# A change to a kernel

A Trainium2 kernel in raw Bass for eight cores. Each change is traced through the code before it is run; then its result is given, and at the end why.

## The inputs

From the reference program:

~~~python
kernel_name = 'mk_vit_tower_cls_d1_tok_img1024_r4_9a590f'
~~~

The reference program's inputs, by name, type and shape, before any split over the cores:

~~~text
x: float32 [16, 512, 256, 4]
cls_tok: float32 [1, 1, 256]
L0_tok_weight: float32 [256, 4]
L0_tok_weighted_sum: float32 [256, 256]
L0_attn_W_kv_down: float32 [256, 128]
L0_attn_W_k_up: float32 [128, 256]
L0_attn_W_v_up: float32 [128, 256]
L0_attn_W_q: float32 [256, 256]
L0_attn_W_q_rope: float32 [256, 32]
L0_attn_W_k_rope: float32 [128, 32]
L0_attn_W_o: float32 [256, 256]
L0_ffn_w_up: float32 [1024, 256]
L0_ffn_w_down: float32 [256, 1024]
~~~

## The kernel

This version passes the check below. Parts that the changes do not touch are left out, as marked.

~~~python
from contextlib import ExitStack
import concourse.bass as bass
from concourse import mybir
F32 = mybir.dt.float32
F32R = mybir.dt.float32r
BF16 = mybir.dt.bfloat16
ALU = mybir.AluOpType
ACT = mybir.ActivationFunctionType
AX_X = mybir.AxisListType.X
P = 128
LN_EPS = 1e-5
RMS_EPS = 1e-8
MASKED = -1e30
def constant_layout(head_count, tokens):
    widths = {"identity": P, "ones": P, "head_of": 2 * head_count, "causal": P, "fold": 64, "select": 2,
              "powers": 8, "rope": tokens}
    at, first = {}, 0
    for name, width in widths.items():
        at[name] = (first, width)
        first += width
    return at, first
def vit_tower_kernel(nc, x, cls_tok, tok_sum, tok_weight, w_kv_down, w_k_up, w_v_up, w_q,
                     w_q_rope, w_k_rope, w_o, w_ffn_up, w_ffn_down, constants, out):
    B, _, PAIRS, KT, PT = x.shape
    T = PAIRS * PT
    D = cls_tok.shape[2]
    DIN = tok_weight.shape[0]
    DC = w_kv_down.shape[1]
    DR = w_q_rope.shape[1]
    FF = w_ffn_up.shape[1]
    H = 16
    HD = D // H
    TT = T // P
    FT = D // P
    GT = FF // P
    HALF = DR // 2
    GH = 4
    NG = H // GH
    HT = H // FT
    SCALE = float(HD + DR) ** -0.5
    CONTENT = 3 * HD
    ROWS = CONTENT + DR
    CROSS = 2 * DR + 2
    LAG = 4
    VW = HD + 1
    OW = 32
    RING = 2
    G_RING = 4
    WARM = 60
    at, n_const = constant_layout(H, T)
    XU = KT // 2
    GU = GT // 2
    ABS_STEPS = 4
    TERNARY_WIDTH = FF // 2
    TERNARY_STEPS = FT * FF // TERNARY_WIDTH
    WEIGHTS = 2
    S_AT = {0: (0, 3 * P), 2: (0, 0), 3: (1, 0), 1: (2, 0)}
    PT_AT = {0: (0, 0), 1: (1, 0), 3: (1, 3 * P), 2: (2, 0)}
    DIAGONAL = ((0, 1), (3, 2))
    S_ORDER = (2, 0, 3, 1)
    PT_UNITS = (512, 512, 256)
    PW = sum(PT_UNITS)
    P_RING = GH + 1
    ctx = ExitStack()
    with ctx:
        def sb(name, shape, dt=F32):
            return ctx.enter_context(nc.sbuf_tensor(name, shape, dt))
        def sem(name):
            return ctx.enter_context(nc.semaphore(name))
        bank = [ctx.enter_context(nc.psum_tensor(f"bank{n}", [P, 512], F32)) for n in range(8)]
        const = sb("const", [P, n_const])
        def table(name):
            first, width = at[name]
            return const[:, first:first + width]
        ident = table("identity")
        ones = table("ones")
        powers = table("powers").rearrange("p (k i) -> p k i", k=2)
        ident_b = sb("ident_b", [P, P], BF16)
        causal_b = sb("causal_b", [P, P], BF16)
        tok_hi = sb("tok_hi", [P, KT, D], F32R)
        tok_lo = sb("tok_lo", [P, KT, D], F32R)
        widths = {"kv_down": FT * DC, "k_up": D, "v_up": D, "q": FT * D, "o": FT * D,
                  "rot_q": FT * P, "rot_k": P}
        w_at, n_w = {}, 0
        for name, width in widths.items():
            w_at[name] = n_w
            n_w += width
        w_hi = sb("w_hi", [P, n_w], F32R)
        w_lo = sb("w_lo", [P, n_w], F32R)
        up_T = sb("up_T", [P, FT, FF], F32R)
        down_T = sb("down_T", [P, GT, D], F32R)
        k0_both = sb("k0_both", [P, FT, 2, H], F32R)
        k0_rope = sb("k0_rope", [P, H])
        v0_all = sb("v0_all", [P, D])
        def weight(half, name, tile, width, first, count):
            a = w_at[name] + tile * width + first
            return half[:, a:a + count]
        x_in = sb("x_in", [P, XU, 2, PT])
        xT_hi = sb("xT_hi", [P, RING, T], F32R)
        xT_lo = sb("xT_lo", [P, RING, T], F32R)
        xT_halves = (xT_hi, xT_lo)
        h = sb("h", [P, B, TT, D])
        xn = sb("xn", [P, TT, D])
        xn_next = sb("xn_next", [P, TT, D])
        fT_hi = sb("fT_hi", [P, FT, T], F32R)
        fT_lo = sb("fT_lo", [P, FT, T], F32R)
        kept = tok_lo[:, :, :].rearrange("p k n -> p (k n)").rearrange("p (c f n) -> p c f n", c=2, n=T)
        ffn_in = [(kept[:, 0], kept[:, 1]), (fT_hi, fT_lo)]
        latent = sb("latent", [P, 2, T], F32R)
        cT_hi, cT_lo = latent[:, 0, :], latent[:, 1, :]
        qk = sb("qk", [P, 2, 2, FT, T], F32R)
        q_stack = sb("q_stack", [P, 2 * GH, T], F32R)
        k_stack = sb("k_stack", [P, 2 * GH, T], F32R)
        prod = sb("prod", [P, T])
        rope = sb("rope", [2 * DR, 2, T], F32R)
        free_rows = tok_hi[:, :, :].rearrange("p k n -> p (k n)").rearrange("p (s n) -> p s n", n=T)
        q_cross = [sb("q_cross", [P, 2, T], F32R), free_rows[:, 0:2, :]]
        k_cross = [sb("k_cross", [P, 2, T], F32R), free_rows[:, 2:4, :]]
        v = sb("v", [P, 2, TT, H * VW + OW - VW])
        below_width = WEIGHTS * TERNARY_WIDTH // 4
        probs_room = sb("probs_room", [P, P_RING * PW + below_width])
        probs_T = probs_room[:, 0:P_RING * PW].rearrange("p (s n) -> p s n", n=PW)
        oT = sb("oT", [P, NG, T])
        g_first = P_RING * PW - 2 * RING * T
        g_sq = probs_room[:, g_first:g_first + RING * T].rearrange("p (s n) -> p s n", n=T)
        g_sb = probs_room[:, g_first + RING * T:g_first + 2 * RING * T].rearrange("p (s n) -> p s n", n=T)
        late_x = probs_room[:, KT * D:KT * D + XU * T].rearrange("p (u j n) -> p u j n", u=XU, j=2)
        g_halves = qk[:, :, :, :, :].rearrange("p w a t n -> p (w a t) n")
        g_hi = g_halves[:, 0:G_RING, :]
        g_lo = g_halves[:, G_RING:2 * G_RING, :]
        g_acc = prod
        stats = sb("stats", [P, TT, 6])
        moments = sb("moments", [P, TT, 2])
        stats_next = sb("stats_next", [P, TT, 6])
        moments_next = sb("moments_next", [P, TT, 2])
        col = sb("col", [P, 2, TT])
        base = sb("base", [P, 2, TT])
        root = sb("root", [P, 2, TT])
        base_next = sb("base_next", [P, 1, TT])
        root_next = sb("root_next", [P, 1, TT])
        neg_s0 = sb("neg_s0", [P, 2, TT, H])
        row_max = sb("row_max", [P, 2, TT])
        shift = sb("shift", [P, TT, H], F32R)
        p0 = sb("p0", [P, TT, H])
        denom = sb("denom", [P, TT, H])
        recip = sb("recip", [P, TT, H])
        o_flat = oT[:, :, :].rearrange("p g n -> p (g n)")
        sum_T = o_flat[:, 0:FT * D].rearrange("p (t n) -> p t n", n=D)
        weight_all = o_flat[:, FT * D:FT * D + DIN * D].rearrange("p (d n) -> p d n", n=D)
        tok_prod = probs_room[:, 0:KT * D].rearrange("p (k n) -> p k n", n=D)
        x_flat = x_in[:, :, :, :].rearrange("p u k n -> p (u k n)")
        assert FT * FF == GT * D == XU * T
        p0_v0 = x_flat[:, 0:TT * D].rearrange("p (i n) -> p i n", n=D)
        up_flat = up_T[:, :, :].rearrange("p t n -> p (t n)")
        down_flat = down_T[:, :, :].rearrange("p t n -> p (t n)")
        below = probs_room[:, P_RING * PW:].bitcast(mybir.dt.uint8).rearrange("p (s n) -> p s n", s=2)
        w_raw = v[:, :, :, :].rearrange("p b i n -> p (b i n)")[:, 0:n_w]
        row = sb("row", [1, 2, D])
        cls_x = sb("cls_x", [P, FT, 2], F32R)
        cls_g = sb("cls_g", [P, 2, GT], F32R)
        w_rope_raw = g_sb[:, 0, 0:FT * DR].rearrange("p (t n) -> p t n", n=DR)
        w_rope_k_raw = g_sb[:, 1, 0:DR]
        k_rope_twice = g_sq[:, 0, 0:P]
        warm = g_sq[:, 1, 0:P // 2].bitcast(BF16)
        tiny = table("causal")[:, 0:64]
        abs_sums = tiny[:, 16:16 + WEIGHTS * ABS_STEPS]
        small = table("causal")[:, 64:P]
        cls_base, cls_root, base_ffn, root_ffn, col_ffn = (
            small[:, n * 2 * TT:(n + 1) * 2 * TT].rearrange("p (k i) -> p k i", k=2) for n in range(5))
        cls_stats, cls_moments, cls_scale = small[0:1, 40:46], small[0:1, 46:48], small[0:1, 48:49]
        scratch = nc.dram_tensor("qk_scratch", [B, 2, FT, 3, P, T], F32, kind="Internal").ap()
        s_tok_in = sem("token_weights_loaded")
        s_const = sem("constants_loaded")
        s_rope_table = sem("rope_table_loaded")
        s_cls_in = sem("cls_token_loaded")
        s_rope_weights = sem("rotary_weights_loaded")
        s_weights = sem("attention_weights_loaded")
        s_ffn_in = sem("ffn_weights_loaded")
        s_x = [sem(f"x_place{n}_loaded") for n in range(XU)]
        s_late_x = [sem(f"late_x_place{n}_loaded") for n in range(XU)]
        s_stored = sem("rows_stored")
        s_tok_prod = [sem("tok_product_ready"), sem("tok_product_ready_on_pool")]
        s_tok_hi = sem("tok_hi_ready")
        s_tok_lo = sem("tok_lo_ready")
        s_weight_raw = sem("rotary_weights_ready")
        s_weight_hi = sem("weight_hi_ready")
        s_weight_lo = sem("weight_lo_ready")
        s_tables = sem("mask_tables_ready")
        s_select = sem("select_rows_ready")
        s_warm = sem("warm_up_operand_ready")
        s_ones = sem("value_ones_ready")
        s_abs = sem("abs_sums_ready")
        s_below = sem("below_bound_ready")
        s_bounds = sem("ternary_bounds_ready")
        s_ternary = sem("ternary_step")
        s_cls = sem("cls_operand_ready")
        s_cls_gelu = sem("cls_gelu_ready")
        s_cls_row = sem("cls_row_ready")
        filled = [sem(f"bank{n}_filled") for n in range(8)]
        drained = [sem(f"bank{n}_drained") for n in range(8)]
        s_xT_hi = sem("xT_hi_ready")
        s_xT_lo = sem("xT_lo_ready")
        s_tok_used = sem("xT_used")
        s_xn_a = sem("normed_tokens_ready")
        s_xn_b = sem("normed_attention_ready")
        s_fT_hi = sem("fT_hi_ready")
        s_half = sem("proj_hi_ready")
        s_scratch = [sem(f"scratch{t}_written") for t in range(FT)]
        s_stack = [sem(f"stack_pair{n}_loaded") for n in range(GH)]
        s_cross = sem("cross_rows_loaded")
        s_shift = sem("shift_ready")
        s_masked = sem("probabilities_masked")
        s_pv = sem("values_summed")
        s_p0_in = sem("p0_exponent_ready")
        s_p0 = sem("p0_ready")
        s_p0v0 = sem("p0_v0_ready")
        s_g_split = sem("g_split_ready")
        s_g_sum = sem("g_squares_summed")
        s_g_sq = sem("g_squares_ready")
        s_down = sem("down_used")
        s_out = sem("out_rows_ready")
        s_base = sem("power_base_ready")
        s_root = sem("power_ready")
        s_base_next = sem("next_power_base_ready")
        s_root_next = sem("next_power_ready")
        s_dve = sem("vector_step")
        HALVES = ((0, 0), (1, 0), (0, 1))
        w_half = (w_hi, w_lo)
        out_tiles = out[:, 1:T + 1, :].rearrange("b (i p) n -> b p i n", p=P)
        N_WEIGHTS = 5
        rope_first = at["rope"][0]
        assert B == 2
        SLOTS = 3 * H
        F_CHUNKS, B_CHUNKS, G_CHUNKS = PAIRS * XU + 13 + TT, 2 + 4, PAIRS * GU + 3
        W_CHUNKS, C_CHUNKS, U_CHUNKS, T_CHUNKS = 4, 7, WEIGHTS * (ABS_STEPS + TERNARY_STEPS + 2), 5
        def slots_of(**fillers):
            slots = [""] * (SLOTS + 3 * (LAG + 1))
            for which, at_slots in fillers.items():
                for slot in at_slots:
                    slots[slot] += which
            return slots
        SCHEDULE_0 = "ffcffcffwcffccwfnfnwwfcfnfcfffffffnfnffnffn"
        N_SLOTS = [2, 2, 6, 7, 9, 12, 18, 21, 25, 27, 29, 29, 32, 35, 37, 39, 41, 42]
        U_SLOTS = [[13, 14, 16, 17, 19, 20, 21, 24, 25, 28, 37, 38, 40, 41, 43, 44, 46, 47], [6, 13]]
        B_SLOTS = [[15, 18, 21, 27, 38, 41], [15, 23, 25, 33, 45, 50]]
        SCHEDULE_3 = "tgDgtdgDgdggdDtgdgDdgDgdteDeegeeeteeeee"
        parts = [
            {"front": 0, "schedule": SCHEDULE_0},
            {"attend": 0, "front": 1, "schedule": slots_of(n=N_SLOTS, u=U_SLOTS[0])},
            {"attend": 1, "back": 0, "schedule": slots_of(u=U_SLOTS[1], b=B_SLOTS[0], B=B_SLOTS[1])},
            {"back": 1, "schedule": SCHEDULE_3},
        ]
        text = "".join("".join(part["schedule"]) for part in parts)
        for which, chunks in (("f", F_CHUNKS), ("n", F_CHUNKS), ("b", B_CHUNKS), ("B", B_CHUNKS),
                              ("d", B_CHUNKS), ("D", B_CHUNKS),
                              ("g", G_CHUNKS), ("e", G_CHUNKS), ("w", W_CHUNKS), ("c", C_CHUNKS),
                              ("u", U_CHUNKS), ("t", T_CHUNKS)):
            assert text.count(which) == chunks, which
        EARLY = SCHEDULE_0.count("n")
        na = [sum("attend" in q for q in parts[:k]) for k in range(len(parts) + 1)]
        nf = [sum("front" in q for q in parts[:k]) for k in range(len(parts) + 1)]
        bank_of, fill_of, read_of, before = {}, {}, {}, {}
        fills, reads = [0] * 8, [0] * 8
        def place(unit, n, own_fill=True):
            bank_of[unit], before[unit] = n, reads[n]
            fills[n] += own_fill
            reads[n] += 1
            fill_of[unit], read_of[unit] = fills[n], reads[n]
        SCORES, PROBS, FILLERS, ANY = (0, 1, 6), (2, 3), (4, 5), (0, 1, 2, 3, 4, 5)
        turn = dict.fromkeys((SCORES, PROBS, FILLERS, ANY), 0)
        def place_in_turn(unit, banks):
            place(unit, banks[turn[banks] % len(banks)])
            turn[banks] += 1
        beside_attention = [False]
        def place_filler(unit):
            place_in_turn(unit, FILLERS if beside_attention[0] else ANY)
        def place_half(unit, p):
            if beside_attention[0]:
                place_in_turn(unit, FILLERS)
            else:
                place(unit, 6 + p)
        stack_load, loads = {}, [0] * GH
        def place_stack(k, j):
            loads[j % GH] += (2 if j >= GH else 4) * 16
            stack_load[(k, j)] = loads[j % GH]
        raises, raised = {}, [0]
        def place_raise(*norm):
            raised[0] += 1
            raises[norm] = raised[0]
        counts = {}
        def count_up(semaphore, *unit):
            counts[semaphore] = counts.get(semaphore, 0) + 1
            counts[(semaphore,) + unit] = counts[semaphore]
        def place_back(k, p):
            for i in (2 * p, 2 * p + 1):
                place_filler(("oTok", k, i))
                count_up("p0_v0", k, i)
                count_up("rows", "attended", k, i)
                yield
            place_filler(("fT1", k, p))
            count_up("features", "fT1", k, p)
            yield
            place_filler(("y", k, p))
            place_raise("norm", k, p)
            yield
            for i in (2 * p, 2 * p + 1):
                count_up("rows", "normed", k, i)
            yield
            place_filler(("fT2", k, p))
            count_up("features", "fT2", k, p)
            yield
        def place_ffn(image):
            for m in range(G_CHUNKS):
                if m < PAIRS * GU:
                    place_filler(("g", image, *divmod(m, GU)))
                if m == PAIRS * GU + 1:
                    place_filler(("ss", image, 1))
                    place_raise("ss", image, 1)
                if 2 <= m < PAIRS * GU + 2 and (m - 2) % GU == 0:
                    place_half(("d", image, (m - 2) // GU), (m - 2) // GU)
                if m == GU + 1:
                    place_filler(("ss", image, 0))
                    place_raise("ss", image, 0)
                yield
        def place_front(k):
            for n in range(PAIRS * XU + 1):
                if n and (n - 1) % XU == 0:
                    place_half(("h", k, (n - 1) // XU), (n - 1) // XU)
                yield
            place_filler(("fT0", k, 0))
            count_up("features", "fT0", k, 0)
            yield
            yield
            place_filler(("fT0", k, 1))
            count_up("features", "fT0", k, 1)
            yield
            for unit in (("c", k), ("q", k, 0), ("rot", k), ("k", k, 0), ("rope", k), ("q", k, 1),
                         ("k", k, 1), ("v", k, 0), ("v", k, 1), ("s0", k)):
                place_filler(unit)
                yield
            for _ in range(TT - 1):
                yield
        def place_weights():
            for _ in range(W_CHUNKS):
                yield
        def place_cls():
            yield
            place_raise("cls", 0)
            yield
            for n in range(2):
                place_filler(("cls", n))
                yield
            yield
            for n in range(2, 4):
                place_filler(("cls", n))
                yield
        def place_ternary():
            for w in range(WEIGHTS):
                for n in range(ABS_STEPS + TERNARY_STEPS + 2):
                    if n == ABS_STEPS:
                        place_filler(("total", w))
                    yield
        def place_row():
            place_raise("cls", 1)
            yield
            for n in range(4, 8):
                place_filler(("cls", n))
                if n == 6:
                    place_raise("cls", 2)
                yield
        attended = [k for k, part in enumerate(parts) if "attend" in part]
        def head_at(step):
            if 0 <= step < H * len(attended):
                return attended[step // H], step % H
        def pair_at(step):
            if step % 2 == 1 and head_at(step - 2):
                k, hd = head_at(step - 2)
                return k, hd // 2
        def steps_of(k):
            first = H * attended.index(k)
            return range(first, first + H + (LAG + 1) * (k == attended[-1]))
        def place_attention():
            for step in range(H * len(attended) + LAG):
                head = head_at(step - LAG)
                if head_at(step):
                    place_in_turn(("s", *head_at(step), 0), SCORES)
                if head:
                    place_in_turn(("sT", *head, 0), PROBS)
                if pair_at(step):
                    place_in_turn(("m", *pair_at(step)), SCORES)
                if head_at(step):
                    place_in_turn(("s", *head_at(step), 1), SCORES)
                if head:
                    place_in_turn(("sT", *head, 1), PROBS)
                if head_at(step):
                    place_in_turn(("s", *head_at(step), 2), SCORES)
                if head:
                    place_in_turn(("sT", *head, 2), PROBS)
        fillers = {"f": place_front(0), "n": place_front(1), "b": place_back(2, 0), "B": place_back(2, 1),
                   "d": place_back(3, 0), "D": place_back(3, 1),
                   "g": place_ffn(0), "e": place_ffn(1), "w": place_weights(), "c": place_cls(),
                   "u": place_ternary(), "t": place_row()}
        for k, part in enumerate(parts):
            if k == attended[0]:
                place_attention()
            beside_attention[0] = "attend" in part
            if "attend" in part:
                for g in range(NG):
                    place(("o", k, g), 7, own_fill=False)
                for j in range(GH, H // 2):
                    place_stack(k, j)
            for which in "".join(part["schedule"]):
                next(fillers[which])
            if "front" in part:
                for j in range(GH):
                    place_stack(k + 1, j)
        def full(*unit):
            return filled[bank_of[unit]], fill_of[unit]
        def read(*unit):
            return drained[bank_of[unit]], read_of[unit]
        def of(*unit):
            return bank[bank_of[unit]]
        def weight_part(n):
            return slice(n * n_w // W_CHUNKS, (n + 1) * n_w // W_CHUNKS)
        def ternary_part(n):
            return slice(n * TERNARY_WIDTH, (n + 1) * TERNARY_WIDTH)
        def tokens_done(k, u):
            p, n = divmod(u, XU)
            if n == XU - 1:
                return full("h", k, p)
            return s_tok_used, (PAIRS * nf[k] + p) * (XU - 1) + n + 1
        def down_done(u):
            (image, p), n = divmod(u // GU, PAIRS), u % GU
            if n == GU - 1:
                return full("d", image, p)
            return s_down, (PAIRS * image + p) * (GU - 1) + n + 1
        def squares_summed(u):
            pair, n = divmod(u, GU)
            return s_g_sum, pair * (GU - 1) + max(n, 1)
        def summed_by_pool(image, p):
            return GU - 1 if (image, p) == (B - 1, PAIRS - 1) else GU
        def run_parts(attend, front, back, ffn, weights, cls, ternary, cls_row):
            fillers = {"f": front(0, 0), "n": front(1, 1), "b": back(2, 0, 0), "B": back(2, 0, 1),
                       "d": back(3, 1, 0), "D": back(3, 1, 1), "g": ffn(0),
                       "e": ffn(1), "w": weights(), "c": cls(), "u": ternary(), "t": cls_row()}
            for k, part in enumerate(parts):
                def slots(part=part, k=k):
                    for slot in range(3 * len(steps_of(k))):
                        for which in part["schedule"][slot]:
                            next(fillers[which])
                        yield
                if "attend" in part:
                    s = slots()
                    attend(k, part["attend"], lambda s=s: next(s))
                    for _ in s:
                        pass
                else:
                    for which in part["schedule"]:
                        next(fillers[which])
        def ring_of(k):
            return 2 * RING if k == 0 else RING
        def xT(half, k, u):
            n = u % ring_of(k)
            return xT_halves[half][:, n, :] if n < RING else (q_stack, k_stack)[half][:, GH + n, :]
        def x_unit(k, u):
            return (late_x if k == 0 and u >= XU else x_in)[:, u % XU]
        def x_loaded(k, u):
            if k == 0:
                return (s_late_x if u >= XU else s_x)[u % XU], 16
            return s_x[u % XU], 16 * (2 + u // XU)
        def low_of_x(k, u):
            def unit(half):
                return xT(half, k, u).rearrange("p (j n) -> p j n", j=2)
            return unit(1), x_unit(k, u), unit(0).bitcast(F32)
        with nc.Block() as block:
            @block.sync
            def _(sp):
                def load_x(image, u):
                    p, n = divmod(u, XU)
                    sp.dma_start(x_unit(image, u), x[image, :, p, 2 * n:2 * n + 2, :]
                                 ).then_inc(x_loaded(image, u)[0], 16)
                def x_used(image, u):
                    sp.wait_ge(s_xT_lo, PAIRS * XU * image + u + 1)
                def write_scratch(image, w, t):
                    hi_rows, lo_row = ((0, 3, 2), 1) if w == 0 else ((0, 2, 1), 2)
                    sp.dma_start(
                        scratch[image, w, t, hi_rows[0]:hi_rows[1]:hi_rows[2]].rearrange("r p n -> p r n"),
                        qk[:, w, 0, t, :].bitcast(F32).unsqueeze(1).broadcast_to([P, 2, T])
                        ).then_inc(s_scratch[t], 16)
                    sp.dma_start(scratch[image, w, t, lo_row],
                                 qk[:, w, 1, t, :].bitcast(F32)).then_inc(s_scratch[t], 16)
                def load_stack(image, j):
                    t, first = divmod(2 * j, HT)
                    slot = 2 * (j % GH)
                    for w, stack in ((0, q_stack), (1, k_stack)):
                        rows = scratch[image, w, t].rearrange("r p n -> (r p) n") \
                            .rearrange("(rows j) n -> rows j n", j=HT)
                        sp.dma_start(stack[0:CONTENT, slot:slot + 2, :].bitcast(F32),
                                     rows[:, first:first + 2, :]).then_inc(s_stack[j % GH], 16)
                def load_rope(j):
                    for w, stack in ((0, q_stack), (1, k_stack)):
                        sp.dma_start(
                            stack[CONTENT:ROWS, 2 * j:2 * j + 2, :].bitcast(F32),
                            rope[w * DR:(w + 1) * DR, 0:1, :].bitcast(F32).broadcast_to([DR, 2, T])
                            ).then_inc(s_stack[j], 16)
                def load_cross(image):
                    for w, cross, halves in ((0, q_cross[image], (1, 0)), (1, k_cross[image], (0, 1))):
                        for n, half in enumerate(halves):
                            sp.dma_start(
                                cross[n * DR:(n + 1) * DR, :, :].bitcast(F32),
                                rope[w * DR:(w + 1) * DR, half:half + 1, :].bitcast(F32)
                                .broadcast_to([DR, 2, T])).then_inc(s_cross, 16)
                def project(k, image, t):
                    for w, name in ((0, "q"), (1, "k")):
                        sp.wait_ge(*read(name, k, t))
                        write_scratch(image, w, t)
                def scratch_written(k, t):
                    sp.wait_ge(s_scratch[t], 16 * 4 * (nf[k] + 1))
                def store_rows(p, image):
                    sp.wait_ge(s_out, PAIRS * image + p + 1)
                    sp.dma_start(out_tiles[image, :, 2 * p:2 * p + 2, :],
                                 (xn, xn_next)[image][:, 2 * p:2 * p + 2, :]).then_inc(s_stored, 16)
# ... lines 523 to 525 left out
                def load(dst, src, semaphore):
                    sp.dma_start(dst, src).then_inc(semaphore, 16)
                def raw(name, t, n):
                    return w_raw[:, w_at[name]:w_at[name] + t * n].rearrange("p (t n) -> p t n", n=n)
# ... lines 530 to 538 left out
                def next_pair(k, j):
                    last = j - GH if j >= GH else j + H // 2 - GH
                    sp.wait_ge(*full("sT", k, 2 * last + 1, 2))
# ... lines 542 to 601 left out
            def _(pool):
# ... lines 603 to 608 left out
                def raise_base(base, root, rows, cols, *norm):
                    pool.wait_ge(s_base, raises[norm])
                    nc.gpsimd.tensor_tensor(root[0:rows, :, cols], base[0:rows, :, cols],
                                            powers[0:rows, :, cols], ALU.pow).then_inc(s_root, 1)
# ... lines 613 to 679 left out
                def cls_row():
                    raise_base(cls_base, cls_root, 1, slice(0, 1), "cls", 1)
                    yield
                    yield
                    yield
                    raise_base(cls_base, cls_root, 1, slice(0, 1), "cls", 2)
                    yield
                    yield
                def front(k, image):
                    for n in range(F_CHUNKS):
                        if n in (PAIRS * XU - 2, PAIRS * XU + 1):
                            p = int(n > PAIRS * XU)
                            cols = slice(2 * p, 2 * p + 2)
                            pool.wait_ge(s_base_next, PAIRS * nf[k] + p + 1)
                            nc.gpsimd.tensor_tensor(root_next[:, 0, cols], base_next[:, 0, cols],
                                                    powers[:, 0, cols], ALU.pow).then_inc(s_root_next, 1)
                        if k and EARLY <= n < PAIRS * XU:
                            pool.wait_ge(s_xT_hi, PAIRS * XU * nf[k] + n + 1)
                            nc.gpsimd.tensor_tensor(*low_of_x(k, n), ALU.subtract).then_inc(s_xT_lo, 1)
                        yield
# ... lines 700 to 735 left out
                def copy(dst, src):
                    return nc.scalar.activation(dst, src, ACT.Copy)
                def load(dst, src, semaphore):
                    act.dma_start(dst, src).then_inc(semaphore, 16)
# ... lines 740 to 744 left out
                        def exponentials(u):
                            at, n = step - LAG, PT_UNITS[u]
                            if u == 0 and at >= P_RING:
                                act.wait_ge(s_pv, (at - P_RING) // GH + 1)
                            act.wait_ge(*full("sT", *head, u))
                            nc.scalar.activation(
                                probs_T[:, at % P_RING, 512 * u:512 * u + n], of("sT", *head, u)[:, 0:n], ACT.Exp,
                                scale=SCALE).then_inc(drained[bank_of[("sT", *head, u)]], 1)
# ... lines 753 to 782 left out
                def weights():
                    for n in range(W_CHUNKS):
                        if n == 0:
                            act.wait_ge(s_weight_raw, 1)
                            act.wait_ge(s_weights, 16 * N_WEIGHTS)
                        copy(w_hi[:, weight_part(n)], w_raw[:, weight_part(n)]).then_inc(s_weight_hi, 1)
                        yield
                def cls():
                    while True:
                        yield
                def ternary():
                    while True:
                        yield
                def cls_row():
                    yield
                    yield
                    act.wait_ge(s_cls, 4)
                    nc.scalar.activation(tiny[:, 56:64], tiny[:, 48:56], ACT.Gelu).then_inc(s_cls_gelu, 1)
                    yield
                    yield
                    yield
                def features_hi(k, stage, p, halves=(fT_hi, fT_lo)):
                    act.wait_ge(*full(stage, k, p))
                    copy(halves[0][:, :, p * PT:(p + 1) * PT],
                         of(stage, k, p)[:, :].rearrange("p (f n) -> p f n", f=FT)).then_inc(s_fT_hi, 1)
                def back(k, image, p):
                    yield
                    yield
                    features_hi(k, "fT1", p)
                    yield
                    yield
                    yield
                    features_hi(k, "fT2", p, ffn_in[image])
                    yield
# ... lines 817 to 832 left out
                    def take_h(p):
                        act.wait_ge(*full("h", k, p))
                        copy(h[:, image, 2 * p:2 * p + 2, :].rearrange("p i n -> p (i n)"),
                             of("h", k, p)[:, :]).then_inc(drained[bank_of[("h", k, p)]], 1)
# ... lines 837 to 865 left out
                    def half(name, w, t):
                        act.wait_ge(*full(name, k, t))
                        copy(qk[:, w, 0, t, :], of(name, k, t)[:, :]).then_inc(s_half, 1)
# ... lines 869 to 899 left out
            def _(dve):
                steps = [0]
                def link(ins):
                    steps[0] += 1
                    ins.then_inc(s_dve, 1)
                    dve.wait_ge(s_dve, steps[0])
                def low(dst, src, hi):
                    return nc.vector.tensor_tensor(dst, src, hi.bitcast(F32), ALU.subtract)
# ... lines 908 to 912 left out
                def norm(dst, src, moments, scale, i):
                    return nc.vector.tensor_scalar(dst[:, i, :], src[:, i, :], moments[:, i, 0:1],
                                                   scale[:, i:i + 1], ALU.subtract, ALU.mult)
                def moments_of(tiles, src, stats, moments):
                    for i in tiles:
                        last = nc.vector.bn_stats(stats[:, i, :], src[:, i, :])
                    link(last)
                    for i in tiles:
                        last = nc.vector.bn_aggr(moments[:, i, :], stats[:, i, :])
                    link(last)
                def features_lo(k, stage, p, halves=(fT_hi, fT_lo)):
                    dve.wait_ge(s_fT_hi, counts[("features", stage, k, p)])
                    cols = slice(p * PT, (p + 1) * PT)
                    low(halves[1][:, :, cols], of(stage, k, p)[:, :].rearrange("p (f n) -> p f n", f=FT),
                        halves[0][:, :, cols]).then_inc(drained[bank_of[(stage, k, p)]], 1)
                def raise_row(values, *norm):
                    for n, (value, eps) in enumerate(values):
                        last = nc.vector.tensor_scalar(cls_base[0:1, n, 0:1], value, eps, None, ALU.add)
                    last.then_inc(s_base, 1)
                    dve.wait_ge(s_root, raises[norm])
# ... lines 933 to 945 left out
                def take(n, dst, src):
                    dve.wait_ge(*full("cls", n))
                    nc.vector.tensor_copy(dst, src).then_inc(drained[bank_of[("cls", n)]], 1)
                def select_rows(image):
                    for j in range(2):
                        nc.vector.tensor_copy(
                            k_cross[image][2 * DR:CROSS, j, :],
                            table("select")[2 * DR:CROSS, j:j + 1].broadcast_to([2, T])).then_inc(s_select, 1)
                def weights():
                    while True:
                        yield
# ... lines 957 to 1058 left out
                def p0_exponent(k, image):
                    dve.wait_ge(s_shift, H * (na[k] + 1))
                    nc.vector.tensor_tensor(denom[:, :, :], shift[:, :, :].bitcast(F32),
                                            neg_s0[:, image, :, :], ALU.subtract).then_inc(s_p0_in, 1)
# ... lines 1063 to 1173 left out
                def front(k, image):
                    done = PAIRS * XU * nf[k]
                    def moments_next_of(p):
                        tiles = slice(2 * p, 2 * p + 2)
                        dve.wait_ge(*read("h", k, p))
                        moments_of((2 * p, 2 * p + 1), h[:, image], stats_next, moments_next)
                        nc.vector.tensor_scalar(base_next[:, 0, tiles], moments_next[:, tiles, 1], 1.0,
                                                LN_EPS, ALU.mult, ALU.add).then_inc(s_base_next, 1)
                    def norm_next(p):
                        dve.wait_ge(s_root_next, PAIRS * nf[k] + p + 1)
                        for i in (2 * p, 2 * p + 1):
                            norm(xn_next, h[:, image], moments_next, root_next[:, 0, :], i
                                 ).then_inc(s_xn_a, 1)
                    for u in range(PAIRS * XU):
                        if k == 0 and u < DIN:
                            dve.wait_ge(s_tok_hi, u + 1)
                            low(tok_lo[:, FT * u:FT * (u + 1), :], tok_prod[:, FT * u:FT * (u + 1), :],
                                tok_hi[:, FT * u:FT * (u + 1), :]).then_inc(s_tok_lo, 1)
                        if k == 0 or u < EARLY:
                            dve.wait_ge(s_xT_hi, done + u + 1)
                            nc.vector.tensor_tensor(*low_of_x(k, u), ALU.subtract).then_inc(s_xT_lo, 1)
# ... lines 1195 to 1208 left out
                    def half(unit, dst, src, hi):
                        halves[0] += 1
                        dve.wait_ge(s_half, halves[0])
                        low(dst, src, hi).then_inc(drained[bank_of[unit]], 1)
                    def half_of(name, w, t):
                        half((name, k, t), qk[:, w, 1, t, :], of(name, k, t)[:, :], qk[:, w, 0, t, :])
# ... lines 1215 to 1243 left out
            def _(pe):
                fT = (fT_hi, fT_lo)
                cT = (cT_hi, cT_lo)
                def claim(*unit):
                    if before[unit] > 0:
                        pe.wait_ge(drained[bank_of[unit]], before[unit])
                    return bank[bank_of[unit]]
                def product(dst, pairs, lows=0, lows_ready=()):
                    for n, (lhsT, rhs) in enumerate(pairs):
                        if n == len(pairs) - lows:
                            for ready in lows_ready:
                                pe.wait_ge(*ready)
                        last = nc.tensor.matmul(dst, lhsT, rhs, start=n == 0, stop=n == len(pairs) - 1)
                    return last
                def fill(unit, dst, pairs, *lows):
                    product(dst, pairs, *lows).then_inc(filled[bank_of[unit]], 1)
                def from_features(name, width, first):
                    return [(weight(w_half[a], name, f, width, first, P), fT[c][:, f, :])
                            for a, c in HALVES for f in range(FT)]
                def from_latent(name, first):
                    return [(weight(w_half[a], name, 0, 0, first, P), cT[c]) for a, c in HALVES]
                def transpose_features(k, stage, p, rows, ready, count):
                    dst = claim(stage, k, p)
                    for j in range(2):
                        i = 2 * p + j
                        pe.wait_ge(ready, count(i))
                        for f in range(FT):
                            at_col = f * PT + j * P
                            last = nc.tensor.transpose(dst[:, at_col:at_col + P],
                                                       rows[:, i, f * P:f * P + P], ident)
                    last.then_inc(filled[bank_of[(stage, k, p)]], 1)
# ... lines 1275 to 1291 left out
                def shift_rows(k, m):
                    pe.wait_ge(s_shift, H * na[k] + 2 * m + 2)
                    dst = claim("m", k, m)
                    for i in range(TT):
                        last = nc.tensor.matmul(dst[2 * DR:CROSS, i * P:i * P + P],
                                                shift[:, i, 2 * m:2 * m + 2].bitcast(F32), ident,
                                                start=True, stop=True)
                    last.then_inc(filled[bank_of[("m", k, m)]], 1)
# ... lines 1300 to 1333 left out
                def attend(k, image, slot):
                    for step in steps_of(k):
# ... lines 1336 to 1358 left out
                        slot()
                def raw(name, tile, width, first, count):
                    return weight(w_raw, name, tile, width, first, count)
                one = ones[0:1, 0:1]
                def row_to_columns(n, ready):
                    pe.wait_ge(s_cls, ready)
                    dst = claim("cls", n)
                    for t in range(FT):
                        last = product(dst[:, t:t + 1], [(row[0:1, 1, t * P:t * P + P], one)])
                    last.then_inc(filled[bank_of[("cls", n)]], 1)
                def weights():
                    while True:
                        yield
# ... lines 1372 to 1400 left out
                def ternary():
                    for w in range(WEIGHTS):
                        for _ in range(ABS_STEPS):
                            yield
                        pe.wait_ge(s_abs, (w + 1) * ABS_STEPS)
                        fill(("total", w), claim("total", w)[:, 0:ABS_STEPS],
                             [(ones, abs_sums[:, w * ABS_STEPS:(w + 1) * ABS_STEPS])])
                        for _ in range(TERNARY_STEPS + 2):
                            yield
# ... lines 1410 to 1465 left out
                    def up(p, n):
                        if n == 0:
                            pe.wait_ge(s_fT_hi, counts[("features", "fT2", 2 + image, p)])
                        dst = claim("g", image, p, n)
                        for j in range(2):
                            ft = 2 * n + j
                            last = product(dst[:, j * PT:j * PT + PT],
                                           [(up_T[:, f, ft * P:ft * P + P],
                                             halves[c][:, f, p * PT:p * PT + PT])
                                            for c in range(2) for f in range(FT)],
                                           FT, [read("fT2", 2 + image, p)] if n + j == 0 else ())
                        last.then_inc(filled[bank_of[("g", image, p, n)]], 1)
# ... lines 1478 to 1490 left out
                    def sum_squares(p):
                        first_unit, n = GU * (PAIRS * image + p), summed_by_pool(image, p)
                        pe.wait_ge(*squares_summed(first_unit + n - 1))
                        if n < GU:
                            pe.wait_ge(s_g_sq, first_unit + GU)
                        dst = claim("ss", image, p)
                        for i in range(2):
                            last = product(dst[:, i:i + 1],
                                           [(squares[:, j * PT + i * P:j * PT + i * P + P], ones[:, 0:1])
                                            for squares in (g_acc, g_sq[:, (GU - 1) % RING, :])[:1 + GU - n]
                                            for j in range(2)])
                        last.then_inc(filled[bank_of[("ss", image, p)]], 1)
# ... lines 1503 to 1597 left out
_INS = ["x", "cls_tok", "L0_tok_weighted_sum", "L0_tok_weight", "L0_attn_W_kv_down", "L0_attn_W_k_up",
        "L0_attn_W_v_up", "L0_attn_W_q", "L0_attn_W_q_rope", "L0_attn_W_k_rope", "L0_attn_W_o",
        "L0_ffn_w_up", "L0_ffn_w_down"]
CORES = 8
HEADS = 16
def shape_constants(head_count, tokens, head_dim, rope_dim):
# ... lines 1604 to 1606 left out
    def put(name, value):
        first, n = at[name]
        c[:value.shape[0], first:first + n] = value
# ... lines 1610 to 1626 left out
    put("powers", np.tile(np.repeat(np.float32([-0.5, 0.5]), 4), (P, 1)))
# ... lines 1628 to 1634 left out
def laid_out(name, a, head_dim):
    import numpy as np
    if name == "x":
        b, t, i, d = a.shape
        a = a.reshape(b, t // (2 * P), 2 * P, i // P, P, d).transpose(0, 4, 1, 5, 3, 2)
        a = a.reshape(b, P, t // (2 * P), d * (i // P), 2 * P)
    elif name in ("L0_tok_weighted_sum", "L0_tok_weight", "L0_ffn_w_up", "L0_ffn_w_down"):
        a = a.T
    elif name in ("L0_attn_W_q", "L0_attn_W_k_up"):
        a = a.reshape(a.shape[0], -1, P // head_dim, head_dim).transpose(0, 1, 3, 2).reshape(a.shape)
    return np.ascontiguousarray(a)
def kernel(**inputs):
# ... lines 1647 to 1654 left out
    for name in _INS:
# ... lines 1656 to 1658 left out
        args.append(nc.dram_tensor(f"in_{name}", shape, mybir.dt.from_np(a.dtype), kind="ExternalInput").ap())
    c = shape_constants(HEADS, tokens, head_dim, inputs["L0_attn_W_q_rope"].shape[1])
    arrays["in_constants"] = c
    args.append(nc.dram_tensor("in_constants", c.shape, F32, kind="ExternalInput").ap())
    args.append(nc.dram_tensor("out_0", (share, tokens + 1, dim), F32, kind="ExternalOutput").ap())
# ... lines 1664 to 1668 left out
~~~

## The check

Each version is built for the chip and then run in the instruction-level simulator with its race detector on. The run must end, and the outputs must be finite and agree with the reference within bounds. A version can fail by a data race, a semaphore race, a deadlock, NaN or inf, wrong values, a read of memory that it has not written, or a refusal by the build. The simulator fills memory that was never written with NaN and refuses most reads of bytes that still belong to an earlier tile.

## Change 1, to the kernel above

~~~diff
--- before.py
+++ after.py
@@ -239,9 +239,9 @@
                 for slot in at_slots:
                     slots[slot] += which
             return slots
-        SCHEDULE_0 = "ffcffcffwcffccwfnfnwwfcfnfcfffffffnfnffnffn"
-        N_SLOTS = [2, 2, 6, 7, 9, 12, 18, 21, 25, 27, 29, 29, 32, 35, 37, 39, 41, 42]
-        U_SLOTS = [[13, 14, 16, 17, 19, 20, 21, 24, 25, 28, 37, 38, 40, 41, 43, 44, 46, 47], [6, 13]]
+        SCHEDULE_0 = "ffcffcffwcffccwfnfnwwfcfnfcfffffffnfffnff"
+        N_SLOTS = [1, 3, 5, 6, 8, 9, 12, 15, 19, 22, 25, 27, 29, 30, 32, 35, 37, 39, 41, 42]
+        U_SLOTS = [[13, 14, 16, 17, 19, 20, 21, 24, 25, 28], [0, 1, 3, 4, 6, 7, 9, 10, 12, 13]]
         B_SLOTS = [[15, 18, 21, 27, 38, 41], [15, 23, 25, 33, 45, 50]]
         SCHEDULE_3 = "tgDgtdgDgdggdDtgdgDdgDgdteDeegeeeteeeee"
         parts = [
@@ -256,7 +256,7 @@
                               ("g", G_CHUNKS), ("e", G_CHUNKS), ("w", W_CHUNKS), ("c", C_CHUNKS),
                               ("u", U_CHUNKS), ("t", T_CHUNKS)):
             assert text.count(which) == chunks, which
-        EARLY = SCHEDULE_0.count("n")
+        EARLY = PAIRS * XU - 1
         na = [sum("attend" in q for q in parts[:k]) for k in range(len(parts) + 1)]
         nf = [sum("front" in q for q in parts[:k]) for k in range(len(parts) + 1)]
         bank_of, fill_of, read_of, before = {}, {}, {}, {}
~~~

### Trace

1. Hunks in order.
- `SCHEDULE_0`: the string loses two `n`, and the fifth `n` moves from after the 21st `f` to after the 23rd.
- `N_SLOTS`: 20 entries instead of 18, starting at slots 1, 3, 5, 6, 8, 9, 12, 15.
- `U_SLOTS`: part 1 keeps ten entries, and part 2 gets ten at slots 0 to 13.
- `EARLY`: `PAIRS * XU - 1` instead of the count of `n` in the string. It touches who increments `s_xT_lo`.
- Indirectly touched: banks 4 to 7 through `place_half` and `place_filler`.

2. Do the build's counts hold? The old string has 25 `f` and 7 `n`, and 7 + 18 = 25 = `F_CHUNKS` = PAIRS\*XU + 13 + TT. With T = 512, PAIRS = 2, TT = 4, this gives XU = 4. The new string has 25 `f`, 5 `n`, 7 `c`, 4 `w`, and 5 + 20 = 25. `U_CHUNKS` is 2\*(4+4+2) = 20, and 10 + 10 = 20. Every `assert text.count(which) == chunks` holds.

3. `EARLY` was 7 and is 8 - 1 = 7. DVE still does the low halves of image 1's units 0 to 6, and Pool does unit 7. The value is unchanged; units 5 and 6 now run in part 1.

4. Two engines increment `s_xT_lo`: could Pool's unit 7 arrive before DVE's unit 6 and satisfy a wait for 15? Pool waits `s_xT_hi` at 16, which alone does not show DVE's low 6 finished. Pool's chunk 6 comes first and waits `s_base_next` at 3, raised by DVE in `moments_next_of(0)`. The DVE queue is strict FIFO. If that call follows low 6 in the u loop, it orders the two. Its call site is left out. Neither engine's own front order changes, so this chain is the same wherever the chunks fall among the slots.

5. Loads of x. `x_unit(1, u)` is `x_in[:, u % 4]`, so units 4 to 7 need places read by units 0 to 3. These belong to chunks 0 to 3, whose four `n` stand in unchanged positions (after f 9, 10, 12, 20). Their dependence on `x_used` therefore stays in part 0; SP's call sites are left out.

6. Banks for image 1's `h`. `h(1,0)` is placed at chunk 1 in part 0: bank 6, as before. `h(1,1)` is placed at chunk 5. That chunk was in part 0 (bank 7) and now lies in slot 1 of part 1, where `beside_attention` is true, so `place_in_turn(unit, FILLERS)` gives bank 4. Is bank 4 taken while this sum stays open over chunks 5 to 8 (slots 1, 3, 5, 6)? The next filler is `fT0(1,0)` at slot 8, bank 5. `fT0(1,1)` at slot 12 takes bank 4 with `before` including the read of `h(1,1)`, and `claim` waits on it. Users found through `bank_of` follow, such as `take_h` and `tokens_done`. Bank 7 loses a user before `o`, which is harmless.

7. Bank 6 and head 0's third score. SCORES is (0, 1, 6), so `("s", 0th head, 2)` takes bank 6 and its claim waits for the drain of `h(1,0)`. PE finishes `h(1,0)` at chunk 4, in part 0. ACT's `take_h(0)` may now fall in slot 1 or 3. It waits only for `full("h", 1, 0)`. Exponentials wait for `sT`, first at step `LAG` = 4, so they do not hold ACT back at step 0. No cycle in printed lines; ACT's exact call site is left out.

8. Chunks 5 to 8 by hand. ACT hi 6 at slot 3 would need ring place 0, freed by unit 4's matmuls on PE at slot 1. DVE low 6 is slot 3; PE uses unit 6 at slot 5. ACT hi 7 at slot 5 needs unit 5 done (PE, slot 3), and Pool's low 7 follows at slot 5. PE uses unit 7 at slot 6. Each wait points to the same or an earlier slot.

9. Later fillers alternate: c 5, q0 4, total0 5, rot 4, k0 5, rope 4, q1 5, k1 4, v0 5, v1 4, s0 5. Then total1 takes bank 4 at slot 6 of part 2. Slots rise and each `claim` carries its drain count.

10. Aliases. `free_rows` lies over `tok_hi`, last read at chunk 8, now slot 6 rather than 2. The `select_rows(1)` call is left out; a DVE wait for `h(1,1)` before low 6 would hang, but nothing printed places one there. `p0_v0` lies in `x_flat`; whether the ternary's scratch does too is left out. Ternary still ends at slot 13, and `back` starts at 15. total1 waits `s_abs` for 8 in any part.

11. Weighing: counts, banks and semaphore totals close. The riskiest new access is the accumulation of `h(1,1)` in bank 4 beside attention, closed by `pe.wait_ge(drained[bank_of[unit]], before[unit])`. Remaining doubt is about unseen call sites for `x_flat` and `tok_hi`. The forecast is a pass.

Verdict before the run: it passes the check (chance of passing: 71 in 100).

### Result

The version passed the check. It also gave the right result on a Trainium2 chip.

## Why change 1 passed

A near version failed with a semaphore race:

~~~text
SemaphoreRace: Pool (I-242) increments semaphore 151:xT_lo_ready from 13 to 14 and is not ordered after PE (I-2288)'s wait for it >= 13, which can be met by DVE (I-1094) (incremented it to 13) and also by this update: on hardware the wait may pass after either.
~~~

From that version to this one:

~~~diff
--- before.py
+++ after.py
@@ -257,5 +257,5 @@
                               ("u", U_CHUNKS), ("t", T_CHUNKS)):
             assert text.count(which) == chunks, which
-        EARLY = SCHEDULE_0.count("n")
+        EARLY = PAIRS * XU - 1
         na = [sum("attend" in q for q in parts[:k]) for k in range(len(parts) + 1)]
         nf = [sum("front" in q for q in parts[:k]) for k in range(len(parts) + 1)]
~~~

The easiest break is `s_xT_lo`, which two engines increment while PE waits on it by value. Image 0 brings it to 8, so image 1's unit u should bring it to 9 + u. The shortened `SCHEDULE_0` holds 5 `n`. With `EARLY = SCHEDULE_0.count("n")`, DVE would stop after unit 4 (count 13) and Pool would take units 5, 6 and 7.

Pool's unit 5 waits only for `s_xT_hi` at 14, which says nothing about DVE's low half of unit 4. The message names exactly this pair: Pool's update from 13 to 14 can also meet PE's wait for 13, which DVE's increment was meant to meet.

`EARLY = PAIRS * XU - 1` is 7. DVE then makes 9 to 15 and Pool only 16. Before that, at chunk 6, Pool runs `pool.wait_ge(s_base_next, PAIRS * nf[k] + p + 1)`, a wait for 3 that DVE raises. Pool's chunk 5 precedes this wait, so unit 5 lacked the edge. The edge covers unit 7 if DVE raises the 3 after its low half of unit 6; that call is left out, so this last link is likely but not shown.

The deciding rule comes from the message: an update able to meet another increment's wait must be ordered after that wait or after that increment. The earlier kernel got 7 from seven `n`.

The trace in hindsight. The forecast was right. Step 4 decided it: it asked whether Pool's unit 7 could meet PE's wait for 15, and answered with `s_base_next` at 3 ahead of it on Pool, provided DVE's call follows low 6. Step 3 recounted `EARLY` as 7 correctly. Steps 4, 5, 7, 8 and 10 rested partly on left-out call sites. Step 11 ranked bank 4 as the riskiest new access; the near run shows that the shared semaphore breaks when `EARLY` falls to 5, and shows no fault at bank 4. The pass under the race detector settles, for that run, the doubts about `tok_hi` and `x_flat`; the chip run gave the right result.

To carry over. When a schedule string is edited and a constant derived from counting it sets which engine increments a shared semaphore, recompute that constant, and check that the second engine's first increment is ordered after the first engine's last one or after the wait that counts it.
